# A change to a kernel

A Trainium2 kernel in raw Bass for eight cores. Each change is traced through the code before it is run; then its result is given, and at the end why.

## The inputs

The reference program's inputs, by name, type and shape, before any split over the cores:

~~~text
L0_attn_x: float32 [16, 2048, 1024]
L0_attn_ln1_w: float32 [1024]
L0_attn_ln1_b: float32 [1024]
L0_attn_in_proj_w: float32 [4256, 1024]
L0_attn_conv_w: float32 [2176, 4]
L0_attn_conv_b: float32 [2176]
L0_attn_dt_bias: float32 [32]
L0_attn_A_log: float32 [32]
L0_attn_D: float32 [32]
L0_attn_norm_w: float32 [2048]
L0_attn_out_proj_w: float32 [1024, 2048]
L0_attn_ln2_w: float32 [1024]
L0_attn_ln2_b: float32 [1024]
L0_attn_mlp_w1: float32 [4096, 1024]
L0_attn_mlp_b1: float32 [4096]
L0_attn_mlp_w2: float32 [1024, 4096]
L0_attn_mlp_b2: float32 [1024]
L0_ffn_W1: float32 [1024, 4096]
L0_ffn_b1: float32 [4096]
L0_ffn_quantum_phases: float32 [4096]
L0_ffn_quantum_weights_real: float32 [4096]
L0_ffn_quantum_weights_imag: float32 [4096]
L0_ffn_W2: float32 [4096, 1024]
L0_ffn_b2: float32 [1024]
~~~

## The kernel

This version passes the check below. Parts that the changes do not touch are left out, as marked.

~~~python
import math
import numpy as np
import concourse.bass as bass
import concourse.mybir as mybir
from concourse.bass_utils import run_bass_kernel_spmd
F32 = mybir.dt.float32
F16 = mybir.dt.float16
AF = mybir.ActivationFunctionType
ALU = mybir.AluOpType
D = 1024
DI = 2048
NPAIR = 16
DFF = 4096
LSEQ = 2048
T = 4096
TT = 512
NT = T // TT
EPS = 1e-5
NCORE = 8
NCH = 35
XW = 516
NSLOT = 5
KC = 32
KD = 40
MASKED = -30000.0
PI_HI = 3.140625
PI_LO = math.pi - 3.140625
RND = 12582912.0
PCOL = {}
# ... lines 30 to 35 left out
NPRM = _c
class Sem:
    def __init__(self, handle, name):
        self.h = handle
        self.name = name
        self.n = 0
class Prog:
    def __init__(self, nc):
        self.nc = nc
        self.q = {e: [] for e in ("pe", "act", "dve", "pool", "sp")}
        self.own = {e: self.sem("s_" + e) for e in ("pe", "act", "dve", "pool")}
        self.met = {}
    def sem(self, name):
        return Sem(self.nc.alloc_semaphore(name), name)
    def emit(self, e, fn, after=(), sem=None, amt=1, mark=True):
        need = {}
        for tok in after:
            if tok is None:
                continue
            s, v = tok
            if v > self.met.get((e, s.name), 0):
                need[s.name] = (s, v) if s.name not in need or need[s.name][1] < v else need[s.name]
        for s, v in need.values():
            self.met[(e, s.name)] = v
        tok = None
        if sem is None and mark:
            sem = self.own[e]
        if sem is not None:
            sem.n += amt
            tok = (sem, sem.n)
        self.q[e].append((tuple(need.values()), fn, sem, amt))
        return tok
    def dma(self, e, out, in_, after, sem):
        return self.emit(e, lambda g: g.dma_start(out=out, in_=in_), after, sem, 16)
    def finalize(self, blk):
        def runner(name):
            def body(eng):
                for waits, fn, sem, amt in self.q[name]:
                    for s, v in waits:
                        eng.wait_ge(s.h, v)
                    if fn is not None:
                        ins = fn(eng)
                        if sem is not None:
                            ins.then_inc(sem.h, amt)
            return body
        blk.tensor(runner("pe"))
# ... lines 82 to 86 left out
    def __init__(self, items):
        self.items = items
        self.i = 0
        self.hold = [() for _ in items]
    def take(self):
        for _ in self.items:
            k = self.i
            self.i = (self.i + 1) % len(self.items)
            if self.hold[k] is not None:
                after = self.hold[k]
                self.hold[k] = None
                return k, self.items[k], after
        raise AssertionError("ring empty")
    def put(self, k, *toks):
        assert self.hold[k] is None
        self.hold[k] = toks
def build_program():
    nc = bass.Bass("TRN2", target_bir_lowering=False)
    dram = lambda n, sh, dt, k="Internal": nc.dram_tensor(n, sh, dt, kind=k).ap()
    xin = dram("xin", [128, 8 * T], F32, "ExternalInput")
# ... lines 107 to 122 left out
    B = Prog(nc)
    sb = lambda n, sh, dt: nc.alloc_sbuf_tensor(n, sh, dt)
    actb = sb("actb", [128, 32 * TT], F16)
    zx = sb("zx", [128, 16 * TT + 18 * XW], F16)
    X = [sb(f"X{i}", [128, 8 * TT], F16) for i in range(4)]
    H = [sb(f"H{i}", [128, 8 * TT], F16) for i in range(2)]
    wslot = [sb(f"w{i}", [128, 2048], F16) for i in range(NSLOT)]
    L = sb("L", [128, 4096], F16)
    R = [sb(f"R{i}", [128, 512], F16) for i in range(2)]
    RE = [sb(f"RE{i}", [128, 512], F16) for i in range(2)]
# ... lines 133 to 143 left out
    mean = sb("mean", [128, 512], F32)
    rs = sb("rs", [128, 512], F32)
    r12 = sb("r12", [128, 512], F32)
# ... lines 147 to 158 left out
    sbar = sb("sbar", [128, 18 * 4], F16)
    dAb = sb("dA", [128, 64], F32)
    pbank = [nc.alloc_psum_tensor(f"pb{i}", [128, 512], F32) for i in range(8)]
    pf = [p[:, :] for p in pbank]
    ph = [p[:, :].bitcast(F16) for p in pbank]
    dense = Ring([0, 1, 2, 3])
    dering = Ring([4, 5])
    tuy = Ring([6, 7])
    P = lambda n, c=0: prm[:, PCOL[n][0] + c:PCOL[n][0] + c + 1]
    PW = lambda n: prm[:, PCOL[n][0]:PCOL[n][0] + PCOL[n][1]]
    px = lambda i, w=32: prx[:, 32 * i:32 * i + w]
    sbias, Kc = px(0), px(1)
    pxa, pxb, pxc, pxd = (rms[:, 32 * i:32 * i + 32] for i in range(4))
    hb2 = prx[:, 64:72]
    epsc = prx[:, 72:73]
    eps2c = prx[:, 73:74]
    onec = prx[:, 74:75]
    Aneg = prx[:, 75:76]
    zeroc = prx[:, 76:77]
    zc = lambda i: zx[:, i * TT:(i + 1) * TT]
    XS0 = 16 * TT
    xrow = lambda c, a, b: zx[:, XS0 + c * XW + a:XS0 + c * XW + b]
    xdat = lambda c: xrow(c, 4, XW)
    xs_all = zx[:, XS0:XS0 + 18 * XW].rearrange("p (c t) -> p c t", c=18)
    ch = lambda t, c: t[:, c * TT:(c + 1) * TT]
    def mm(out, lhsT, rhs, start, stop, after=(), mark=False, tp=None):
        return B.emit("pe", lambda e: e.matmul(out, lhsT, rhs, start=start, stop=stop, tile_position=tp),
                      after, mark=mark)
    def tr(out, in_, iden, after=(), mark=False):
        return B.emit("pe", lambda e: e.transpose(out, in_, iden), after, mark=mark)
    def act(out, in_, func, after=(), bias=0.0, scale=1.0):
        if func == AF.Copy or (func in (AF.Square, AF.Exp, AF.Silu) and isinstance(bias, float)):
            return B.emit("act", lambda e: e.activation(out, in_, func, scale=scale), after)
        return B.emit("act", lambda e: e.activation(out, in_, func, bias=bias, scale=scale), after)
    def ts(out, in_, s1, s2, o0, o1=None, after=()):
        if o1 is None:
            return B.emit("dve", lambda e: e.tensor_scalar(out, in_, s1, None, o0), after)
        return B.emit("dve", lambda e: e.tensor_scalar(out, in_, s1, s2, o0, o1), after)
    def tt(out, a, b, op, after=()):
        return B.emit("dve", lambda e: e.tensor_tensor(out, a, b, op), after)
    def stt(out, a, s, b, o0, o1, after=()):
        return B.emit("dve", lambda e: e.scalar_tensor_tensor(out, a, s, b, o0, o1), after)
    def cp(out, in_, after=(), eng="dve"):
        return B.emit(eng, lambda e: e.tensor_copy(out, in_), after)
    def fill(out, v, after=(), eng="dve"):
        return B.emit(eng, lambda e: e.memset(out, v), after)
    agenda = {}
    state = {"pos": 0}
    def at(pos, fn, *args):
        assert pos > state["pos"], (pos, state["pos"])
        agenda.setdefault(pos, []).append((fn, args))
    def tick():
        state["pos"] += 1
        for fn, args in agenda.pop(state["pos"], ()):
            fn(*args)
    g_c = B.sem("g_c")
    y_c = B.sem("y_c")
    y_c2 = B.sem("y_c2")
    t_prm = B.dma("sp", prm[:, :], c_prm, (), y_c)
    t_cst = B.dma("sp", iden32[:, :], c_iden[0:64, 0:64], (), y_c2)
    B.dma("pool", iden16[:, :], c_iden, (), g_c)
    t_id16 = B.dma("pool", neg[:, :], c_low, (), g_c)
    xsem = [B.sem(f"x_ld{i}") for i in range(4)]
    xfree = [()] * 4
    tok = {}
    def load_x(key, t, src, slot):
        assert xfree[slot] is not None
        tok[key] = B.dma("pool", X[slot][:, :], src, xfree[slot], xsem[slot])
        xfree[slot] = None
    ttile = lambda d, t: d[:, t * 8 * TT:(t + 1) * 8 * TT]
    load_x(("x", 1, 0), 0, ttile(xin, 0), 0)
    v_ones = fill(ones16[:, :], 1.0)
    fill(epsc, EPS)
    fill(eps2c, EPS * EPS)
    fill(onec, 1.0)
    fill(zeroc, 0.0)
    t_zero = fill(carry[:, :], 0.0)
    fill(sbar[:, :], 0.0)
    for buf in [BT2] + dxb:
        fill(buf[:, :], 0.0)
    t = ts(pxa, PW("th"), 1.0 / math.pi, RND, ALU.mult, ALU.add, (t_prm,))
    t = ts(pxa, pxa, -RND, None, ALU.add, after=(t,))
    t = stt(pxb, pxa, -PI_HI, PW("th"), ALU.mult, ALU.add, (t,))
    t = stt(pxb, pxa, -PI_LO, pxb, ALU.mult, ALU.add, (t,))
    t_r = t
    a1 = act(pxc, pxb, AF.Sin, (t_r,), scale=0.5)
# ... lines 245 to 254 left out
    t_prep = ts(hb2, PW("b2"), 0.5, None, ALU.mult)
    NUNIT = {"f1": 16, "f2": 16, "ip": 18, "op": 8, "m1": 16, "m2": 16}
# ... lines 257 to 288 left out
    def load_unit(after):
        i = wstate["next"]
        if i >= len(units):
            return
        wstate["next"] += 1
        k, u = units[i]
        s = i % NSLOT
        cols = min(2048, wsrc[k].shape[1] - u * 2048)
        sl = wslot[s][:, 0:cols]
        part = slice(u * 2048, u * 2048 + cols)
        if (k, u) in incache:
            loaded[i] = B.dma("sp", sl, cache[k][:, part], tuple(after) + tuple(incache[(k, u)]), wsem[s])
        else:
            loaded[i] = B.dma("pool", sl, wsrc[k][:, part], after, wcsem[s])
            incache[(k, u)] = (B.dma("sp", cache[k][:, part], sl, (loaded[i],), wbsem[s]),)
    def unit(k, u):
        i = wstate["use"]
        assert units[i] == (k, u), (units[i], k, u)
        wstate["use"] += 1
        return wslot[i % NSLOT], loaded[i], i
    def unit_done(i, t_pe):
        k, u = units[i]
        after = [t_pe]
        if i < 32:
            after += list(incache[(k, u)])
        load_unit(after)
    for _ in range(NSLOT):
        load_unit(())
    load_x(("x", 1, 1), 1, ttile(xin, 1), 1)
    for k in range(2):
        fill(RE[k][:, :], 0.0, eng="pool")
        t = fill(R[k][:, :], 0.0, eng="pool")
        B.dma("pool", R[k][KC:KD, :], c_neg, (t,), g_c)
    t = fill(L[:, :], 0.0, eng="pool")
    t_ind = B.dma("pool", L[0:KD, :], c_ind, (t,), g_c)
    csem = [B.sem(f"cast{i}") for i in range(2)]
    cast_i = [0]
    def cast_job(k, a, b):
        s = csem[cast_i[0] % 2]
        cast_i[0] += 1
        t_c = B.dma("pool", cache[k][:, a:b], wsrc[k][:, a:b], ((s, s.n),) if s.n else (), s)
        for u in range(a // 2048, (b + 2047) // 2048):
            incache[(k, u)] = incache.get((k, u), ()) + (t_c,)
    jobs = []
    for k in ("ip", "m1", "m2"):
        tot = wsrc[k].shape[1]
        jobs += [(k, a, min(a + 4096, tot)) for a in range(0, tot, 4096)]
    for j, job in enumerate(jobs):
        at(700 + 65 * j, cast_job, *job)
    opst = Ring([0, 1])
    opsem = [B.sem(f"op_ld{i}") for i in range(2)]
    opwb = [B.sem(f"op_wb{i}") for i in range(2)]
    opo = {}
    def op_load(j):
        a = j * 512
        k, _, after = opst.take()
        t_l = B.dma("pool", exd[k][:, :], wsrc["op"][:, a:a + 512], after, opsem[k])
        opo[j] = (k, t_l)
    def op_scale(j):
        a = j * 512
        k, t_l = opo[j]
        kc0 = (a // 128) % 16
        nwb = prm[:, PCOL["nw"][0] + kc0:PCOL["nw"][0] + kc0 + 4].unsqueeze(2).to_broadcast([128, 4, 128])
        t_v = tt(Gb[k][:, 0:512].rearrange("p (k m) -> p k m", k=4),
                 exd[k][:, :].rearrange("p (k m) -> p k m", k=4), nwb, ALU.mult,
                 (t_l, (opwb[k], opwb[k].n) if opwb[k].n else None))
        opst.put(k, t_v)
        t_w = B.dma("pool", cache["op"][:, a:a + 512], Gb[k][:, 0:512], (t_v,), opwb[k])
        u = a // 2048
        incache[("op", u)] = incache.get(("op", u), ()) + (t_w,)
    for j in range(32):
        at(1100 + 40 * j, op_load, j)
        at(1120 + 40 * j, op_scale, j)
    sqr = Ring(sqb)
    lntr = Ring(lnt)
    cvr = Ring(cvb)
    tmpr = Ring(tmpb)
    xrr = Ring(xrb)
    hfree = [(), ()]
    def ln_stats(key, src, ready, pos, d, ring, lag):
        st = {}
        def sums(c):
            if c == 0:
                st["s"] = ring.take()
                st["q"] = ring.take()
            ks, bs, af = st["s"]
            st["ts"] = mm(pf[bs], ones16[:, :], ch(src, c), c == 0, c == 7,
                          (af if c == 0 else ()) + (tok[ready(c)], v_ones), mark=(c == 7))
            k, buf, af = sqr.take()
            st[c] = (k, buf, act(buf[:, :], ch(src, c), AF.Square, af + (tok[ready(c)],)))
        def squares(c):
            kq, bq, af = st["q"]
            k, buf, t_a = st[c]
            t_p = mm(pf[bq], ones16[:, :], buf[:, :], c == 0, c == 7,
                     (af if c == 0 else ()) + (t_a,), mark=True)
            sqr.put(k, t_p)
            st["tq"] = t_p
        for c in range(8):
            at(pos + c * d, sums, c)
            at(pos + c * d + lag, squares, c)
        def moments():
            ks, bs, _ = st["s"]
            kq, bq, _ = st["q"]
            af = lnfree["m"]
            t_m = ts(mean[:, :], pf[bs], 1.0 / D, None, ALU.mult, after=(st["ts"],) + af)
            ring.put(ks, t_m)
            k, buf, af = lntr.take()
            t_2 = tt(buf[:, :], mean[:, :], mean[:, :], ALU.mult, (t_m,) + af)
            t_v = stt(buf[:, :], pf[bq], 1.0 / D, buf[:, :], ALU.mult, ALU.subtract, (st["tq"], t_2))
            ring.put(kq, t_v)
            st["var"] = (k, buf, t_v)
        at(pos + 7 * d + lag + 1, moments)
        def roots(both):
            k, buf, t_v = st["var"]
            t_a = act(rs[:, :], buf[:, :], AF.Ln, (t_v, t_prep), bias=epsc)
            if both:
                t_b = act(r12[:, :], buf[:, :], AF.Ln, bias=eps2c, scale=1.0 + EPS)
            t_a2 = act(rs[:, :], rs[:, :], AF.Exp, (t_a,), scale=-0.5)
            lntr.put(k, t_a2)
            tok[key] = (t_a2,)
            if both:
                t_b2 = act(r12[:, :], r12[:, :], AF.Exp, (t_b,), scale=-0.5)
                tok[key] = (t_a2, t_b2)
        return roots
    lnfree = {"m": ()}
    def ln_apply(key, src, kind, hi, pos, d, aff=None):
        st = {}
        out = H[hi]
        def part(c):
            if c == 0:
                assert hfree[hi] is not None
                st["hf"] = hfree[hi]
                hfree[hi] = None
            if c < 8:
                k, buf, af = lntr.take()
                st[c] = (k, buf, tt(buf[:, :], ch(src, c), mean[:, :], ALU.subtract, af + tok[key]))
            if c > 0:
                k, buf, t_1 = st[c - 1]
                if kind == 0:
                    t_h = tt(ch(out, c - 1), buf[:, :], rs[:, :], ALU.mult, (t_1,) + st["hf"])
                    lntr.put(k, t_h)
                else:
                    if kind == 1:
                        t_u = tt(ch(src, c - 1), buf[:, :], rs[:, :], ALU.mult, (t_1,))
                        tok[(key, "u", c - 1)] = t_u
                    t_2 = tt(buf[:, :], buf[:, :], (r12 if kind == 1 else rs)[:, :], ALU.mult, (t_1,))
                    t_h = act(ch(out, c - 1), buf[:, :], AF.Identity, (t_2,) + st["hf"],
                              bias=P(aff + "b", c - 1), scale=P(aff + "w", c - 1))
                    lntr.put(k, t_h)
                tok[(key, "h", c - 1)] = t_h
            if c == 8:
                lnfree["m"] = (t_h, t_1) if kind == 0 else (t_2,)
        for c in range(9):
            at(pos + c * d, part, c)
    strm = vtrm = cvr
    stsem = [B.sem(f"st{i}") for i in range(4)]
    osem = [B.sem(f"xo{i}") for i in range(2)]
    x2sem = [B.sem(f"x2_{i}") for i in range(2)]
    def f_phase(stage, tiles):
        pend = []
        def relu(item):
            ti, fc, k, buf, t_v = item
            dst = (actb[:, :], zx[:, 0:32 * TT])[ti][:, fc * TT:(fc + 1) * TT]
            t_r = ts(dst, buf[:, :], P("b1", fc), 0.0, ALU.add, ALU.max, (t_v,))
            vtrm.put(k, t_r)
            tok[("act", ti, fc)] = t_r
        for fc in range(32):
            if fc % 2 == 0:
                wb, t_w, ui = unit("f1", fc // 2)
            for ti, tl in enumerate(tiles):
                hi = f_h[(stage, tl)]
                kb, bk, af = dense.take()
                for kc in range(8):
                    o = (fc % 2) * 1024 + kc * 128
                    t_pe = mm(pf[bk], wb[:, o:o + 128], ch(H[hi], kc), kc == 0, kc == 7,
                              (af + (t_w,) if kc == 0 else ()) + (tok[(("lnf", stage, tl), "h", kc)],),
                              mark=(kc == 7))
                    tick()
                if fc == 31:
                    hfree[hi] = (t_pe,)
                ks, sbuf, af = strm.take()
                t_s = act(sbuf[:, :], pf[bk], AF.Sin, af + (t_pe, t_prep), bias=sbias[:, fc:fc + 1], scale=0.1)
                kv, vbuf, af = vtrm.take()
                t_v = stt(vbuf[:, :], sbuf[:, :], Kc[:, fc:fc + 1], pf[bk], ALU.mult, ALU.add, af + (t_s,))
                strm.put(ks, t_v)
                dense.put(kb, t_v)
                if pend:
                    relu(pend.pop())
                pend.append((ti, fc, kv, vbuf, t_v))
            if fc % 2 == 1:
                unit_done(ui, t_pe)
        relu(pend.pop())
        for dc in range(8):
            ua = unit("f2", 2 * dc)
            ub = unit("f2", 2 * dc + 1)
            for ti, tl in enumerate(tiles):
                src = (actb[:, :], zx[:, 0:32 * TT])[ti]
                kb, bk, af = dense.take()
                for kc in range(32):
                    wb, t_w, ui = (ua, ub)[kc // 16]
                    o = (kc % 16) * 128
                    t_pe = mm(pf[bk], wb[:, o:o + 128], src[:, kc * TT:(kc + 1) * TT], kc == 0, kc == 31,
                              (af if kc == 0 else ()) + (t_w, tok[("act", ti, kc)]),
                              mark=(kc in (15, 31)))
                    tick()
# ... lines 494 to 501 left out
                if stage == 1:
                    t_v = tt(ch(X[slot], dc), tb[:, :], ch(X[slot], dc), ALU.add, (t_a,))
                    tmpr.put(kt, t_v)
                    if dc == 7:
                        tok[("xd1", tl)] = B.dma("pool", ttile(xd1, tl), X[slot][:, :], (t_v,), stsem[slot])
                        xfree[slot] = (tok[("xd1", tl)],)
                else:
                    t_v = tt(tb[:, :], tb[:, :], ch(X[slot], dc), ALU.add, (t_a,))
                    o = tl * 8 * TT + dc * TT
                    t_o = B.dma("pool", xout[:, o:o + TT], tb[:, :], (t_v,), osem[kt])
                    tmpr.put(kt, t_o)
                    if dc == 7:
                        xfree[slot] = (t_v,)
        ipt["opdone"] = sdone["pe"] = (t_pe,)
    f_h = {}
    f_x = lambda stage, tl: (0, 1, 2, 3, 0, 1, 2, 1)[tl] if stage == 1 else (tl + 3) % 4
    m_x = lambda p: (p + 3) % 4
    def ln_f(stage, tl, hi, pos, apos, d=6, da=6, ring=tuy):
        f_h[(stage, tl)] = hi
        slot = f_x(stage, tl)
        key = ("lnf", stage, tl)
        roots = ln_stats(key, X[slot], lambda c: ("x", stage, tl), pos, d, ring, 9)
        at(pos + 7 * d + 22, roots, False)
        ln_apply(key, X[slot], 0, hi, apos, da)
    sdone = {"pe": (), "dve": (), "act": ()}
    scsem = B.sem("scr_st")
    llsem = B.sem("scr_ld")
    ipt = {}
    def ip_phase(p):
        for g in range(NCH):
# ... lines 532 to 534 left out
            for kc in range(8):
                o = (g % 2) * 1024 + kc * 128
                t_pe = mm(pf[bk], wb[:, o:o + 128], ch(H[1], kc), kc == 0, kc == 7,
                          (af + (t_w,) if kc == 0 else ()) + (tok[(("lnm", p), "h", kc)],),
                          mark=(kc == 7))
                tick()
            if g % 2 == 1 or g == NCH - 1:
                unit_done(ui, t_pe)
            if g == 0:
                t_e = ts(exd[0][0:64, :], pf[bk][0:64, :], P("dtb")[0:64, :], 80.0, ALU.add, ALU.min,
                         (t_pe,) + sdone["act"])
                ipt["dtr"] = t_e
            elif g == 1 or g == 2 or g % 2 == 1:
                c = 15 + g if g in (1, 2) else (g - 3) // 2
                t_e = act(xdat(c), pf[bk], AF.Copy, (t_pe,) + sdone["dve"])
                ipt[("raw", c)] = t_e
            else:
                t_e = act(zc((g - 4) // 2), pf[bk], AF.Silu, (t_pe,) + ipt["opdone"])
                ipt[("z", (g - 4) // 2)] = t_e
            dense.put(kb, t_e)
        hfree[1] = (t_pe,)
    def conv_pair(ca, cb, pos):
        st = {}
        def taps0():
            for c in (ca, cb):
                k, buf, af = cvr.take()
                t_a = act(buf[:, :], xrow(c, 1, 513), AF.Copy, af + (ipt["tail"], ipt[("raw", c)]), scale=P("cw", c * 4))
                st[c] = (k, buf, t_a)
                ipt[("tailout", c)] = cp(sbar[:, c * 4:c * 4 + 3], xrow(c, 513, 516), (ipt[("raw", c)], ipt["tail"]), "pool")
        def taps():
            for j in range(1, 4):
                for c in (ca, cb):
                    k, buf, t_1 = st[c]
                    st[c] = (k, buf, stt(buf[:, :], xrow(c, 1 + j, 513 + j), P("cw", c * 4 + j), buf[:, :],
                                         ALU.mult, ALU.add, (t_1,)))
        def out():
            for c in (ca, cb):
                k, buf, t_1 = st[c]
                t_a = act(xdat(c), buf[:, :], AF.Silu, (t_1, ipt[("tailout", c)]), bias=P("cb", c))
                cvr.put(k, t_a)
                ipt[("xs", c)] = t_a
        at(pos, taps0)
        at(pos + 5, taps)
        at(pos + 26, out)
    def ip_side(p):
        i0 = start[("IP", p)]
        def begin():
            if p % 4 == 0:
                ipt["tail"] = fill(xs_all[:, :, 1:4], 0.0, sdone["pe"] + sdone["dve"])
                if p > 0:
                    t_c = fill(carry[:, :], 0.0, sdone["pe"] + tuple(tok[("carry", i)] for i in range(NPAIR)))
                    for i in range(NPAIR):
                        tok[("carry", i)] = t_c
            else:
                ipt["tail"] = cp(xs_all[:, :, 1:4], sbar[:, :].rearrange("p (c t) -> p c t", c=18)[:, :, 0:3],
                                 sdone["pe"] + sdone["dve"] + (ipt[("tailout", 15)],))
        at(i0 + 1, begin)
        conv_pair(16, 17, i0 + 27)
        for j in range(8):
            conv_pair(2 * j, 2 * j + 1, i0 + 53 + 32 * j)
        dtv, wv, cum = exd[0], exd[1], exd[2]
        hi16 = Gb[0][0:64, 0:512]
        def softplus():
            t_a = act(dtv[0:64, :], dtv[0:64, :], AF.Exp, (ipt["dtr"],))
            ipt["dt"] = act(dtv[0:64, :], dtv[0:64, :], AF.Ln, (t_a,), bias=onec[0:64, :])
        def scans():
            t_a = ts(wv[0:64, :], dtv[0:64, :], Aneg[0:64, :], None, ALU.mult, after=(ipt["dt"],))
            for c in range(4):
                s = slice(c * 128, (c + 1) * 128)
                t_s = B.emit("dve", lambda e, s=s: e.tensor_tensor_scan(
                    cum[0:64, s], wv[0:64, s], zeroc[0:64, :].to_broadcast([64, 128]), 0.0, ALU.add, ALU.add), (t_a,))
            t_h = cp(hi16, cum[0:64, :], (t_s, incache[("op", 7)][-1], incache[("op", 7)][-2]) + sdone["pe"])
            c3 = cum[0:64, :].rearrange("p (c t) -> p c t", c=4)
            ipt["cq"] = tt(wv[0:64, :].rearrange("p (c t) -> p c t", c=4),
# ... lines 609 to 616 left out
            for m in range(2):
                dst = L[KC + 4 * m:KC + 4 * m + 4, :].rearrange("c (k h s) -> c k h s", k=2, h=16)
                for k in range(2):
                    ipt["L"] = B.dma("pool", dst[:, k], src[m, :, k], (t_st, t_ind) + sdone["pe"], llsem)
        def decay():
            ipt["cqe"] = act(wv[0:64, :], wv[0:64, :], AF.Exp, (ipt["cq"],), scale=P("lo")[0:64, :])
        def weights():
            ipt["w"] = tt(wv[0:64, :], wv[0:64, :], dtv[0:64, :], ALU.mult, (ipt["cqe"], ipt["dt"]))
        def turn():
            k, bk, af = tuy.take()
            for c in range(4):
                t_p = tr(pf[bk][:, c * 64:(c + 1) * 64], wv[0:64, c * 128:(c + 1) * 128], iden32[0:64, 0:64],
                         af + (ipt["w"], t_cst), mark=(c == 3))
            ipt["tok"] = cp(tok_dt[:, :], pf[bk][:, 0:256], (t_p,) + sdone["dve"])
            tuy.put(k, ipt["tok"])
        def scores():
# ... lines 633 to 637 left out
            t_v = ts(Sm[:, :], pf[bk], 0.5, None, ALU.mult, after=(t_p,))
            tuy.put(k, t_v)
            ipt["Sm"] = t_v
            k, bk, af = tuy.take()
            for c in range(4):
                o = c * 128
                t_p = tr(ph[bk][:, o:o + 128], xrow(16, 4 + o, 132 + o), iden16[:, :], af + (t_id16,), mark=(c == 3))
            t_v = cp(BT2[:, :].rearrange("p (c x) -> p c x", c=4)[:, :, 0:64],
                     ph[bk][:, 0:512].rearrange("p (c x) -> p c x", c=4)[:, :, 0:64], (t_p,) + sdone["pe"])
            t_v = cp(BT2[:, :].rearrange("p (c x) -> p c x", c=4)[:, :, 128:192],
                     ph[bk][:, 0:512].rearrange("p (c x) -> p c x", c=4)[:, :, 64:128], (t_p,) + sdone["pe"])
            tuy.put(k, t_v)
            ipt["BT2"] = t_v
        at(i0 + 11, softplus)
        at(i0 + 24, scans)
        at(i0 + 44, decay)
        at(i0 + 54, weights)
        at(i0 + 92, turn)
        at(i0 + 108, scores)
    exr = Ring(exd)
    Gr = Ring(Gb)
    Er = Ring(Eb)
    dxr = Ring(dxb)
    dxwr = Ring(dxwb)
    hcr = Ring(hcb)
    ytr = Ring(ytb)
    def padded(buf):
        v = buf[:, :].rearrange("p (c x) -> p c x", c=4)
        return v.rearrange("p c (h f) -> p c h f", f=64)[:, :, 0:3:2, :]
    def ssd_side(p, base, S):
# ... lines 668 to 686 left out
        def decays(i):
            s = ps[i]
            s["ex"] = []
            for j in range(2):
# ... lines 691 to 699 left out
                s["ex"].append((ke, ex, t_a))
        def decay_in(i):
            s = ps[i]
            k, bk, af = dering.take()
            t_p = mm(pf[bk], L[:, i * 256 + 64:i * 256 + 192], RE[i // 8][:, :], True, True, af, mark=True)
            ke, eb, afe = Er.take()
            t_a = act(eb[:, :], pf[bk], AF.Exp, (t_p,) + afe)
            s["dA"] = act(dAb[:, 4 * i:4 * i + 4], pf[bk].rearrange("p (c t) -> p c t", c=4)[:, :, 127], AF.Exp)
            dering.put(k, s["dA"])
            s["E"] = (ke, eb, t_a)
        def gates(i):
            s = ps[i]
            kg, gb, afg = Gr.take()
            for j in range(2):
                ke, ex, t_a = s["ex"][j]
                s["G"] = stt(gb[:, j * 512:(j + 1) * 512], ex[:, :], 1.0, Sm[:, :], ALU.min, ALU.mult,
                             (t_a, ipt["Sm"]) + afg)
                exr.put(ke, s["G"])
            s["Gb"] = (kg, gb)
            ke, eb, t_a = s["E"]
            s["C"] = tt(eb[:, :], eb[:, :], xdat(17), ALU.mult, (t_a, ipt[("xs", 17)]))
        def update(i):
            s = ps[i]
            k, bk, af = tuy.take()
# ... lines 724 to 740 left out
            s["hc"] = kh
        def outputs(i):
            s = ps[i]
            k, bk, af = tuy.take()
# ... lines 745 to 762 left out
            s["y"] = (ky, yb, t_y)
        def gate(i):
            s = ps[i]
            ky, yb, t_y = s["y"]
            t_g = tt(zc(i), yb[:, :], zc(i), ALU.mult, (t_y, ipt[("z", i)]))
            ytr.put(ky)
            tok[("g", i)] = t_g
            if i == NPAIR - 1:
                sdone["dve"] = (t_g,)
                sdone["pe"] = ((B.own["pe"], B.own["pe"].n),)
                sdone["act"] = ((B.own["act"], B.own["act"].n), t_g)
        for i in range(NPAIR + 1):
            b = base + i * S
            if i < NPAIR:
                at(b, turn_x, i)
                at(b + 1, decays, i)
                at(b + 14, decay_in, i)
            if i > 0:
                at(b + 9, outputs, i - 1)
            if i < NPAIR:
                at(b + 15, gates, i)
            if i > 0:
                at(b + 13, gate, i - 1)
            if i < NPAIR:
                at(b + 16, update, i)
        return base + NPAIR * S + 13
    def rms_side(base, S, pos):
        st = {}
        def square(i):
            if i == 0:
                st["b"] = dense.take()
            k, buf, af = sqr.take()
            st[i] = (k, buf, act(buf[:, :], zc(i), AF.Square, af + (tok[("g", i)],)))
        def total(i):
            k, buf, t_a = st[i]
            kb, bk, af = st["b"]
            t_p = mm(pf[bk], ones16[:, :], buf[:, :], i == 0, i == NPAIR - 1, (af if i == 0 else ()) + (t_a,), mark=True)
            sqr.put(k, t_p)
            st["t"] = t_p
        q = pos
        for i in range(NPAIR):
            q = max(q + 8, base + (i + 1) * S + 17)
            at(q, square, i)
            at(q + 11, total, i)
        def root():
            kb, bk, _ = st["b"]
            t_a = act(rms[:, :], pf[bk], AF.Ln, (st["t"], t_prep), bias=epsc, scale=1.0 / DI)
            dense.put(kb, t_a)
            tok["rms"] = act(rms[:, :], rms[:, :], AF.Exp, (t_a,), scale=-0.5)
        at(q + 14, root)
        return q + 15
# ... lines 814 to 831 left out
    def m_phase(p):
        slot = m_x(p)
        for fc in range(32):
# ... lines 835 to 849 left out
        def fetch(dc):
            k, buf, af = xrr.take()
            o = p * 8 * TT + dc * TT
            xq[dc] = (k, buf, B.dma("pool", buf[:, :], xd1[:, o:o + TT], af + (tok[("xd1", p)],), xrsem[k]))
        fetch(0)
        for dc in range(8):
# ... lines 856 to 877 left out
            tok[("xd2", p)] = tok.get(("xd2", p), ()) + (t_s,)
        xfree[slot] = (t_1,)
    def x1_again(p):
        xfree_s = m_x(p)
        assert xfree[xfree_s] is not None
        tok[("x1", p)] = B.dma("pool", X[xfree_s][:, :], ttile(xd1, p), xfree[xfree_s] + (tok[("xd1", p)],), xsem[xfree_s])
        xfree[xfree_s] = None
    def x2_load(tl):
        s = f_x(2, tl)
        assert xfree[s] is not None
        tok[("x", 2, tl)] = B.dma("pool", X[s][:, :], ttile(xd2, tl), xfree[s] + tok[("xd2", tl)], xsem[s])
        xfree[s] = None
    def ln_m(p, pos, rpos, apos, d=5, da=9):
        key = ("lnm", p)
        roots = ln_stats(key, X[m_x(p)], lambda c: ("x1", p), pos, d, tuy, 5)
        at(rpos, roots, True)
        ln_apply(key, X[m_x(p)], 1, 1, apos, da, "ln1")
    lp = start[("F", 1, (0, 1))]
    f_h[(1, 0)], f_h[(1, 1)] = 0, 1
    for tl in (0, 1):
        key = ("lnf", 1, tl)
        roots = ln_stats(key, X[tl], lambda c, tl=tl: ("x", 1, tl), 1, 2, tuy, 3)
        at(30, roots, False)
        ln_apply(key, X[tl], 0, tl, 31, 1)
        for q in range(60):
            for fn, args in agenda.pop(q, ()):
                fn(*args)
    for nxt, prev, hs in (((2, 3), (0, 1), (0, 1)), ((4, 5), (2, 3), (0, 1))):
        b = start[("F", 1, prev)]
        for j, tl in enumerate(nxt):
            at(b + 200 + 100 * j, load_x, ("x", 1, tl), tl, ttile(xin, tl), tl % 4)
            ln_f(1, tl, hs[j], b + 530 + 150 * j, b + 620 + 150 * j)
    b = start[("F", 1, (4, 5))]
    at(b + 150, x1_again, 0)
    at(b + 250, load_x, ("x", 1, 6), 6, ttile(xin, 6), 2)
    ln_m(0, b + 525, b + 590, b + 600, da=8)
    ln_f(1, 6, 0, b + 700, b + 790)
    b = start[("IP", 0)]
    at(b + 10, load_x, ("x", 1, 7), 7, ttile(xin, 7), 1)
    b = start[("F", 1, (6,))]
    ln_f(1, 7, 0, b + 300, b + 390, da=9, ring=dense)
    b = start[("F", 1, (7,))]
    at(b + 10, x1_again, 1)
    for p in range(NT):
        ip_side(p)
        mlike = ("F", 1, (7,)) if p == 0 else ("M", p - 1)
        b = start[mlike]
        if p == 0:
            base, S = start[("F", 1, (6,))] + 6, 56
        else:
            base, S = b + 6, 27
        ssd_side(p, base, S)
        q = rms_side(base, S, b + 262)
        o = start[("OP", p)]
        if p + 1 < NT:
            if p > 0:
                at(b + 20, x1_again, p + 1)
            ln_m(p + 1, b + 452, max(q + 1, b + 509), o + 3, d=6)
        else:
            f_h[(2, 0)] = 1
            at(b + 20, x2_load, 0)
            roots = ln_stats(("lnf", 2, 0), X[f_x(2, 0)], lambda c: ("x", 2, 0), b + 452, 6, tuy, 5)
            at(max(q + 1, b + 509), roots, False)
            ln_apply(("lnf", 2, 0), X[f_x(2, 0)], 0, 1, o + 3, 9)
        nx = o + 128
        key = ("ln2", p)
        st8 = ln_stats(key, X[m_x(p)], lambda c, p=p: ("v", p, c), o + 31, 16, dering, 9)
        at(nx + 34, st8, False)
        ln_apply(key, X[m_x(p)], 2, 0, nx + 40, 8, "ln2")
    b = start[("M", 7)]
    at(b + 5, x2_load, 1)
    at(b + 10, x2_load, 2)
    ln_f(2, 1, 1, b + 60, b + 130, da=9)
    ln_f(2, 2, 0, b + 300, b + 380, da=9)
    for nxt, prev in (((3, 4), (1, 2)), ((5, 6), (3, 4))):
        b = start[("F", 2, prev)]
        for j, tl in enumerate(nxt):
            at(b + 100 + 20 * j, x2_load, tl)
            ln_f(2, tl, 1 - j, b + 530 + 150 * j, b + 620 + 150 * j)
    b = start[("F", 2, (5, 6))]
    at(b + 100, x2_load, 7)
    ln_f(2, 7, 1, b + 530, b + 620)
    for phs in phases:
        assert state["pos"] == start[phs], (phs, state["pos"], start[phs])
# ... lines 962 to 974 left out
def pack_w(wm):
    nk = wm.shape[0] // 128
    nm = wm.shape[1] // 128
    return np.ascontiguousarray(wm.reshape(nk, 128, nm, 128).transpose(1, 2, 0, 3).reshape(128, -1), dtype=np.float32)
def fm_vec(v, nch):
    return np.asarray(v, np.float32).reshape(nch, 128).T
def make_inputs(I):
    f = lambda n: np.asarray(I[n], np.float32)
    wt = f("L0_attn_in_proj_w").T
    bcol, ccol, dcol = wt[:, 4096:4160], wt[:, 4160:4224], wt[:, 4224:4256]
    cols = [dcol[:, 0:16], dcol[:, 0:16], dcol[:, 16:32], dcol[:, 16:32]] * 2 + [bcol, bcol, ccol, ccol]
    for i in range(16):
        cols += [wt[:, 2048 + i * 128:2048 + (i + 1) * 128], wt[:, i * 128:(i + 1) * 128]]
    wip = np.concatenate(cols, 1)
    dup = lambda a: np.concatenate([a[0:2048], a[2048:2112], a[2048:2112], a[2112:2176], a[2112:2176]], 0)
    cw = dup(f("L0_attn_conv_w"))
    cb = dup(f("L0_attn_conv_b"))
    prm = np.zeros((128, NPRM), np.float32)
    def put(n, a):
        o, wd = PCOL[n]
        prm[:, o:o + wd] = a
    for n, src, k in [("ln1w", "L0_attn_ln1_w", 8), ("ln1b", "L0_attn_ln1_b", 8), ("ln2w", "L0_attn_ln2_w", 8),
                      ("ln2b", "L0_attn_ln2_b", 8), ("b1", "L0_ffn_b1", 32), ("b2", "L0_ffn_b2", 8),
                      ("th", "L0_ffn_quantum_phases", 32), ("wr", "L0_ffn_quantum_weights_real", 32),
# ... lines 999 to 1004 left out
    twice = lambda v: np.tile(np.concatenate([v[0:16], v[0:16], v[16:32], v[16:32]], 0), (2, 1))
# ... lines 1006 to 1031 left out
def unpack_out(res):
    outs = []
    for c in range(NCORE):
        o = np.asarray(res[c]["xout"]).reshape(128, NT, 8, TT).transpose(1, 3, 2, 0)
        outs.append(o.reshape(2, LSEQ, D))
    return np.concatenate(outs, 0).astype(np.float32)
def kernel(**inputs):
    in_maps = make_inputs(inputs)
    nc = build_program()
    res = run_bass_kernel_spmd(nc, in_maps, core_ids=list(range(NCORE)))
    return unpack_out(res.results)
~~~

## The check

Each version is built for the chip and then run in the instruction-level simulator with its race detector on. The run must end, and the outputs must be finite and agree with the reference within bounds. A version can fail by a data race, a semaphore race, a deadlock, NaN or inf, wrong values, a read of memory that it has not written, or a refusal by the build. The simulator fills memory that was never written with NaN and refuses most reads of bytes that still belong to an earlier tile.

## Change 1, to the kernel above

~~~diff
--- before.py
+++ after.py
@@ -162,8 +162,8 @@
     pf = [p[:, :] for p in pbank]
     ph = [p[:, :].bitcast(F16) for p in pbank]
     dense = Ring([0, 1, 2, 3])
-    dering = Ring([4, 5])
-    tuy = Ring([6, 7])
+    dering = Ring([4, 5, 6])
+    tuy = Ring([7])
     P = lambda n, c=0: prm[:, PCOL[n][0] + c:PCOL[n][0] + c + 1]
     PW = lambda n: prm[:, PCOL[n][0]:PCOL[n][0] + PCOL[n][1]]
     px = lambda i, w=32: prx[:, 32 * i:32 * i + w]
@@ -226,7 +226,12 @@
         tok[key] = B.dma("pool", X[slot][:, :], src, xfree[slot], xsem[slot])
         xfree[slot] = None
     ttile = lambda d, t: d[:, t * 8 * TT:(t + 1) * 8 * TT]
-    load_x(("x", 1, 0), 0, ttile(xin, 0), 0)
+    stage = [actb[:, i * 8192:(i + 1) * 8192].bitcast(F32) for i in range(2)]
+    xst = [B.sem(f"x_st{i}") for i in range(16)]
+    t_xst = {}
+    for tl in range(2):
+        for c in range(8):
+            t_xst[(tl, c)] = B.dma("sp", ch(stage[tl], c), ch(ttile(xin, tl), c), (), xst[tl * 8 + c])
     v_ones = fill(ones16[:, :], 1.0)
     fill(epsc, EPS)
     fill(eps2c, EPS * EPS)
@@ -314,7 +319,6 @@
         load_unit(after)
     for _ in range(NSLOT):
         load_unit(())
-    load_x(("x", 1, 1), 1, ttile(xin, 1), 1)
     for k in range(2):
         fill(RE[k][:, :], 0.0, eng="pool")
         t = fill(R[k][:, :], 0.0, eng="pool")
@@ -334,7 +338,7 @@
         tot = wsrc[k].shape[1]
         jobs += [(k, a, min(a + 4096, tot)) for a in range(0, tot, 4096)]
     for j, job in enumerate(jobs):
-        at(700 + 65 * j, cast_job, *job)
+        at(1030 + 140 * j, cast_job, *job)
     opst = Ring([0, 1])
     opsem = [B.sem(f"op_ld{i}") for i in range(2)]
     opwb = [B.sem(f"op_wb{i}") for i in range(2)]
@@ -357,8 +361,8 @@
         u = a // 2048
         incache[("op", u)] = incache.get(("op", u), ()) + (t_w,)
     for j in range(32):
-        at(1100 + 40 * j, op_load, j)
-        at(1120 + 40 * j, op_scale, j)
+        at(1100 + 55 * j, op_load, j)
+        at(1130 + 55 * j, op_scale, j)
     sqr = Ring(sqb)
     lntr = Ring(lnt)
     cvr = Ring(cvb)
@@ -389,28 +393,24 @@
         def moments():
             ks, bs, _ = st["s"]
             kq, bq, _ = st["q"]
-            af = lnfree["m"]
-            t_m = ts(mean[:, :], pf[bs], 1.0 / D, None, ALU.mult, after=(st["ts"],) + af)
+            t_m = ts(mean[:, :], pf[bs], 1.0 / D, None, ALU.mult, after=(st["ts"],) + lnfree["m"])
             ring.put(ks, t_m)
-            k, buf, af = lntr.take()
-            t_2 = tt(buf[:, :], mean[:, :], mean[:, :], ALU.mult, (t_m,) + af)
-            t_v = stt(buf[:, :], pf[bq], 1.0 / D, buf[:, :], ALU.mult, ALU.subtract, (st["tq"], t_2))
+            t_2 = tt(r12[:, :], mean[:, :], mean[:, :], ALU.mult, (t_m,) + lnfree["r"])
+            t_v = stt(r12[:, :], pf[bq], 1.0 / D, r12[:, :], ALU.mult, ALU.subtract, (st["tq"], t_2))
             ring.put(kq, t_v)
-            st["var"] = (k, buf, t_v)
+            st["var"] = t_v
         at(pos + 7 * d + lag + 1, moments)
         def roots(both):
-            k, buf, t_v = st["var"]
-            t_a = act(rs[:, :], buf[:, :], AF.Ln, (t_v, t_prep), bias=epsc)
+            t_a = act(rs[:, :], r12[:, :], AF.Ln, (st["var"], t_prep) + lnfree["m"], bias=epsc)
+            t_b = act(r12[:, :], r12[:, :], AF.Ln, bias=eps2c, scale=1.0 + EPS) if both else None
+            t_a = act(rs[:, :], rs[:, :], AF.Exp, (t_a,), scale=-0.5)
+            lnfree["r"] = (t_a,)
+            tok[key] = (t_a,)
             if both:
-                t_b = act(r12[:, :], buf[:, :], AF.Ln, bias=eps2c, scale=1.0 + EPS)
-            t_a2 = act(rs[:, :], rs[:, :], AF.Exp, (t_a,), scale=-0.5)
-            lntr.put(k, t_a2)
-            tok[key] = (t_a2,)
-            if both:
-                t_b2 = act(r12[:, :], r12[:, :], AF.Exp, (t_b,), scale=-0.5)
-                tok[key] = (t_a2, t_b2)
+                t_b = act(r12[:, :], r12[:, :], AF.Exp, (t_b,), scale=-0.5)
+                tok[key] = (t_a, t_b)
         return roots
-    lnfree = {"m": ()}
+    lnfree = {"m": (), "r": ()}
     def ln_apply(key, src, kind, hi, pos, d, aff=None):
         st = {}
         out = H[hi]
@@ -425,19 +425,19 @@
             if c > 0:
                 k, buf, t_1 = st[c - 1]
                 if kind == 0:
-                    t_h = tt(ch(out, c - 1), buf[:, :], rs[:, :], ALU.mult, (t_1,) + st["hf"])
+                    t_2 = t_h = tt(ch(out, c - 1), buf[:, :], rs[:, :], ALU.mult, (t_1,) + st["hf"])
                     lntr.put(k, t_h)
                 else:
-                    if kind == 1:
-                        t_u = tt(ch(src, c - 1), buf[:, :], rs[:, :], ALU.mult, (t_1,))
-                        tok[(key, "u", c - 1)] = t_u
-                    t_2 = tt(buf[:, :], buf[:, :], (r12 if kind == 1 else rs)[:, :], ALU.mult, (t_1,))
+                    t_2 = tt(buf[:, :], buf[:, :], (r12 if kind == 1 else rs)[:, :], ALU.mult, (t_1, st.get("u")))
                     t_h = act(ch(out, c - 1), buf[:, :], AF.Identity, (t_2,) + st["hf"],
                               bias=P(aff + "b", c - 1), scale=P(aff + "w", c - 1))
                     lntr.put(k, t_h)
                 tok[(key, "h", c - 1)] = t_h
+            if kind == 1 and c < 8:
+                k, buf, t_1 = st[c]
+                st["u"] = tok[(key, "u", c)] = tt(ch(src, c), buf[:, :], rs[:, :], ALU.mult, (t_1,))
             if c == 8:
-                lnfree["m"] = (t_h, t_1) if kind == 0 else (t_2,)
+                lnfree["m"] = (t_2,)
         for c in range(9):
             at(pos + c * d, part, c)
     strm = vtrm = cvr
@@ -452,10 +452,12 @@
             t_r = ts(dst, buf[:, :], P("b1", fc), 0.0, ALU.add, ALU.max, (t_v,))
             vtrm.put(k, t_r)
             tok[("act", ti, fc)] = t_r
-        for fc in range(32):
-            if fc % 2 == 0:
-                wb, t_w, ui = unit("f1", fc // 2)
-            for ti, tl in enumerate(tiles):
+        uu = {}
+        last = len(tiles) - 1
+        for fc, ti, tl in ((4 * q + j, ti, tl) for q in range(8) for ti, tl in enumerate(tiles) for j in range(4)):
+                if fc // 2 not in uu:
+                    uu[fc // 2] = unit("f1", fc // 2)
+                wb, t_w, ui = uu[fc // 2]
                 hi = f_h[(stage, tl)]
                 kb, bk, af = dense.take()
                 for kc in range(8):
@@ -475,8 +477,8 @@
                 if pend:
                     relu(pend.pop())
                 pend.append((ti, fc, kv, vbuf, t_v))
-            if fc % 2 == 1:
-                unit_done(ui, t_pe)
+                if ti == last and fc % 2 == 1:
+                    unit_done(ui, t_pe)
         relu(pend.pop())
         for dc in range(8):
             ua = unit("f2", 2 * dc)
@@ -516,7 +518,7 @@
     f_h = {}
     f_x = lambda stage, tl: (0, 1, 2, 3, 0, 1, 2, 1)[tl] if stage == 1 else (tl + 3) % 4
     m_x = lambda p: (p + 3) % 4
-    def ln_f(stage, tl, hi, pos, apos, d=6, da=6, ring=tuy):
+    def ln_f(stage, tl, hi, pos, apos, d=6, da=6, ring=dering):
         f_h[(stage, tl)] = hi
         slot = f_x(stage, tl)
         key = ("lnf", stage, tl)
@@ -544,13 +546,13 @@
                 t_e = ts(exd[0][0:64, :], pf[bk][0:64, :], P("dtb")[0:64, :], 80.0, ALU.add, ALU.min,
                          (t_pe,) + sdone["act"])
                 ipt["dtr"] = t_e
-            elif g == 1 or g == 2 or g % 2 == 1:
-                c = 15 + g if g in (1, 2) else (g - 3) // 2
+            elif g < 19:
+                c = 15 + g if g in (1, 2) else g - 3
                 t_e = act(xdat(c), pf[bk], AF.Copy, (t_pe,) + sdone["dve"])
                 ipt[("raw", c)] = t_e
             else:
-                t_e = act(zc((g - 4) // 2), pf[bk], AF.Silu, (t_pe,) + ipt["opdone"])
-                ipt[("z", (g - 4) // 2)] = t_e
+                t_e = act(zc(g - 19), pf[bk], AF.Silu, (t_pe,) + ipt["opdone"])
+                ipt[("z", g - 19)] = t_e
             dense.put(kb, t_e)
         hfree[1] = (t_pe,)
     def conv_pair(ca, cb, pos):
@@ -558,7 +560,8 @@
         def taps0():
             for c in (ca, cb):
                 k, buf, af = cvr.take()
-                t_a = act(buf[:, :], xrow(c, 1, 513), AF.Copy, af + (ipt["tail"], ipt[("raw", c)]), scale=P("cw", c * 4))
+                t_a = B.emit("pool", lambda e, o=buf[:, :], i=xrow(c, 1, 513), k=P("cw", c * 4): e.tensor_scalar(
+                    o, i, k, None, ALU.mult), af + (ipt["tail"], ipt[("raw", c)], t_prm))
                 st[c] = (k, buf, t_a)
                 ipt[("tailout", c)] = cp(sbar[:, c * 4:c * 4 + 3], xrow(c, 513, 516), (ipt[("raw", c)], ipt["tail"]), "pool")
         def taps():
@@ -574,8 +577,8 @@
                 cvr.put(k, t_a)
                 ipt[("xs", c)] = t_a
         at(pos, taps0)
-        at(pos + 5, taps)
-        at(pos + 26, out)
+        at(pos + 8, taps)
+        at(pos + 32, out)
     def ip_side(p):
         i0 = start[("IP", p)]
         def begin():
@@ -589,9 +592,9 @@
                 ipt["tail"] = cp(xs_all[:, :, 1:4], sbar[:, :].rearrange("p (c t) -> p c t", c=18)[:, :, 0:3],
                                  sdone["pe"] + sdone["dve"] + (ipt[("tailout", 15)],))
         at(i0 + 1, begin)
-        conv_pair(16, 17, i0 + 27)
+        conv_pair(16, 17, i0 + 36)
         for j in range(8):
-            conv_pair(2 * j, 2 * j + 1, i0 + 53 + 32 * j)
+            conv_pair(2 * j, 2 * j + 1, i0 + 80 + 26 * j)
         dtv, wv, cum = exd[0], exd[1], exd[2]
         hi16 = Gb[0][0:64, 0:512]
         def softplus():
@@ -649,10 +652,10 @@
             tuy.put(k, t_v)
             ipt["BT2"] = t_v
         at(i0 + 11, softplus)
-        at(i0 + 24, scans)
-        at(i0 + 44, decay)
-        at(i0 + 54, weights)
-        at(i0 + 92, turn)
+        at(i0 + 22, scans)
+        at(i0 + 60, decay)
+        at(i0 + 72, weights)
+        at(i0 + 95, turn)
         at(i0 + 108, scores)
     exr = Ring(exd)
     Gr = Ring(Gb)
@@ -776,15 +779,15 @@
             if i < NPAIR:
                 at(b, turn_x, i)
                 at(b + 1, decays, i)
-                at(b + 14, decay_in, i)
+                at(b + 2, decay_in, i)
             if i > 0:
-                at(b + 9, outputs, i - 1)
+                at(b + 10, outputs, i - 1)
             if i < NPAIR:
-                at(b + 15, gates, i)
+                at(b + 17, gates, i)
             if i > 0:
-                at(b + 13, gate, i - 1)
+                at(b + 14, gate, i - 1)
             if i < NPAIR:
-                at(b + 16, update, i)
+                at(b + 19, update, i)
         return base + NPAIR * S + 13
     def rms_side(base, S, pos):
         st = {}
@@ -889,14 +892,17 @@
         xfree[s] = None
     def ln_m(p, pos, rpos, apos, d=5, da=9):
         key = ("lnm", p)
-        roots = ln_stats(key, X[m_x(p)], lambda c: ("x1", p), pos, d, tuy, 5)
+        roots = ln_stats(key, X[m_x(p)], lambda c: ("x1", p), pos, d, dering, 9)
         at(rpos, roots, True)
         ln_apply(key, X[m_x(p)], 1, 1, apos, da, "ln1")
     lp = start[("F", 1, (0, 1))]
     f_h[(1, 0)], f_h[(1, 1)] = 0, 1
     for tl in (0, 1):
+        for c in range(8):
+            tok[("x0", tl, c)] = act(ch(X[tl], c), ch(stage[tl], c), AF.Copy, (t_xst[(tl, c)],))
+        xfree[tl] = None
         key = ("lnf", 1, tl)
-        roots = ln_stats(key, X[tl], lambda c, tl=tl: ("x", 1, tl), 1, 2, tuy, 3)
+        roots = ln_stats(key, X[tl], lambda c, tl=tl: ("x0", tl, c), 1, 2, dering, 3)
         at(30, roots, False)
         ln_apply(key, X[tl], 0, tl, 31, 1)
         for q in range(60):
@@ -918,6 +924,7 @@
     ln_f(1, 7, 0, b + 300, b + 390, da=9, ring=dense)
     b = start[("F", 1, (7,))]
     at(b + 10, x1_again, 1)
+    ln_m(1, b + 440, b + 500, start[("OP", 0)] + 3)
     for p in range(NT):
         ip_side(p)
         mlike = ("F", 1, (7,)) if p == 0 else ("M", p - 1)
@@ -929,21 +936,20 @@
         ssd_side(p, base, S)
         q = rms_side(base, S, b + 262)
         o = start[("OP", p)]
-        if p + 1 < NT:
-            if p > 0:
-                at(b + 20, x1_again, p + 1)
-            ln_m(p + 1, b + 452, max(q + 1, b + 509), o + 3, d=6)
-        else:
+        if 0 < p < NT - 1:
+            at(start[("M", p - 2)] + 20 if p > 1 else start[("OP", 0)] + 5, x1_again, p + 1)
+            ln_m(p + 1, start[("IP", p)] + 170, b + 425, b + 438, d=6)
+        elif p == NT - 1:
             f_h[(2, 0)] = 1
-            at(b + 20, x2_load, 0)
-            roots = ln_stats(("lnf", 2, 0), X[f_x(2, 0)], lambda c: ("x", 2, 0), b + 452, 6, tuy, 5)
-            at(max(q + 1, b + 509), roots, False)
-            ln_apply(("lnf", 2, 0), X[f_x(2, 0)], 0, 1, o + 3, 9)
+            at(start[("M", p - 2)] + 20, x2_load, 0)
+            roots = ln_stats(("lnf", 2, 0), X[f_x(2, 0)], lambda c: ("x", 2, 0), start[("IP", p)] + 170, 6, dering, 9)
+            at(b + 425, roots, False)
+            ln_apply(("lnf", 2, 0), X[f_x(2, 0)], 0, 1, b + 438, 9)
         nx = o + 128
         key = ("ln2", p)
-        st8 = ln_stats(key, X[m_x(p)], lambda c, p=p: ("v", p, c), o + 31, 16, dering, 9)
+        st8 = ln_stats(key, X[m_x(p)], lambda c, p=p: ("v", p, c), o + 26, 16, dering, 9)
         at(nx + 34, st8, False)
-        ln_apply(key, X[m_x(p)], 2, 0, nx + 40, 8, "ln2")
+        ln_apply(key, X[m_x(p)], 2, 0, nx + 66, 11, "ln2")
     b = start[("M", 7)]
     at(b + 5, x2_load, 1)
     at(b + 10, x2_load, 2)
@@ -983,9 +989,7 @@
     wt = f("L0_attn_in_proj_w").T
     bcol, ccol, dcol = wt[:, 4096:4160], wt[:, 4160:4224], wt[:, 4224:4256]
     cols = [dcol[:, 0:16], dcol[:, 0:16], dcol[:, 16:32], dcol[:, 16:32]] * 2 + [bcol, bcol, ccol, ccol]
-    for i in range(16):
-        cols += [wt[:, 2048 + i * 128:2048 + (i + 1) * 128], wt[:, i * 128:(i + 1) * 128]]
-    wip = np.concatenate(cols, 1)
+    wip = np.concatenate(cols + [wt[:, 2048:4096], wt[:, 0:2048]], 1)
     dup = lambda a: np.concatenate([a[0:2048], a[2048:2112], a[2048:2112], a[2112:2176], a[2112:2176]], 0)
     cw = dup(f("L0_attn_conv_w"))
     cb = dup(f("L0_attn_conv_b"))
~~~

### Trace

**Step 1. Inventory.**
- Rings: `dering` becomes banks 4, 5, 6; `tuy` becomes bank 7.
- First loads: tiles 0 and 1 go as F32 into `actb` by 16 SP DMAs, semaphores `x_st0..15`.
- `load_x(("x",1,1),…)` is gone. Casts run at 1030+140j, `op_load` at 1100+55j, `op_scale` at 1130+55j.
- `moments`/`roots`: the variance is held in `r12` instead of an `lnt` buffer, with new `lnfree["r"]`.
- `ln_apply`: the `u` product moves; `lnfree["m"]` becomes `(t_2,)`.
- `f_phase`: groups of four `fc` per tile, units in `uu`.
- `ip_phase`/`make_inputs`: x columns first, then z.
- `conv_pair`: tap 0 on pool; offsets 8 and 32; spacing 26.
- `ip_side`, `ssd_side`, `ln_m`, `x1_again`, `x2_load` and ln2 positions move. Prologue copies `stage` to X on ACT.

**Step 2. Staging.** `actb` has 16384 F16 columns; each `stage[i]` is 8192 F16 = 4096 F32 = 8 chunks of 512. Each DMA has its own semaphore, and the copy waits for its 16, the full count that the Trainium skill's DMA page requires. Can `relu` overwrite `actb` early? It waits `t_v`, which waits `t_s` on ACT, issued after all 16 copies. The ACT counter closes this, since that queue is strict FIFO. X readers wait `tok[("x0",tl,c)]`. Residual lines of `f_phase` are left out; the printed add waits `t_a`, a later ACT token.

**Step 3. `r12` as variance.** Writer: `t_2 = tt(r12…, (t_m,) + lnfree["r"])`. Earlier ACT readers finish before the Exp token in `lnfree["r"]`. In the `both` case the last Exp on `r12` comes after that token; is it covered? `t_m` waits `lnfree["m"]`, an apply `t_2` that follows `tok[key]`, including `t_b`. This holds only if no moments come between another norm's moments and its apply. Phase lengths are 1024 (pair F), 512 (single F, M), 280 (IP), 128 (OP).
- `ln_m(0)`: moments b+570, apply to b+664; next moments b+752.
- `ln_m(1)`: moments F7+485, apply OP0+3 to +75; ln2(0) moments OP0+148.
- p=1: ln2(0) apply IP1+66 to +154; `ln_m(2)` moments IP1+222, apply M0+438 to +486; ln2(1) moments OP1+148.
- p=7: moments IP7+222, apply M6+438 to +510, ln2 later.

No interleaving appears. On ACT, `t_b` rewrites `r12` in place right after the Ln that reads it. This is write-after-read with no wait between the two, but it is likely accepted. `roots` writes `rs` after `lnfree["m"]`.

**Step 4. `ln_apply`, kind 1.** Part 0: difference, then `u` for 0. Part 1: difference for 1, then `t_2` on buffer 0 waits `st["u"]` of chunk 0, then `u` for 1. Part 8: `t_2` for 7 waits `u` 7. So `(t_2,)` covers `rs`, `r12` and `mean`. Kind 2 gives `st.get("u")` = None, which `emit` skips. Two `lnt` buffers are live, as before.

**Step 5. `f_phase`.** q=0: units 0 and 1 are taken on tile 0 and used again on tile 1; unit 0 is released at tile 1, fc=1, after all its reads. q=7 releases 14 and 15. Two of five slots are held and load order stays 0, 1, 2. `hfree` at fc=31 is set per tile after its last read. Ticks are unchanged.

**Step 6. IP order.** Weights: chunks 0 to 2 unchanged, 3 to 18 are x, 19 to 34 are z. Code: `c = g - 3`, `zc(g - 19)`, 16 each. Raw 2j+1 is issued just after tick 16j+40; `conv_pair` runs at 80+26j, so 80>40 at j=0, 158>88 at j=3, 262>152 at j=7. Pair (16,17): 36>24. `turn` at 95 follows `weights` at 72, and `scores` at 108 follows output 68.

**Step 7. Does `cvr` run empty?** Pair j+1 takes at +26 and pair j gives back at +32, so four buffers are held. The size of `cvb` is left out. The old code bounds it: pair 7 held two from IP0+277 to +303, that is F6+23, while `f_phase` at F6+16 held the pending item, `sbuf` and `vbuf`. Five buffers were live at once without "ring empty", so four fit. The new last pair ends at F6+14, when `f_phase` holds three at most.

**Step 8. Pool tap.** Operands are SBUF only, legal for GpSimd; `prm` is covered by the added `t_prm`. Tap 0 waits tail and raw; the first DVE tap waits its token; `out` overwrites `xdat` after the last tap and `tailout`. The next `begin` waits `sdone["dve"]`, hence these reads. Could pool compute behind pool DMAs lock up? Every wait names a token emitted earlier, so one serial order satisfies all queues.

**Step 9. Bank rings.** Stats hold two of `dering`, leaving one for decays. `ln_m(1)` at F7+440 starts after SSD, which ends at F7+404. ln2 ends at IP+20 before `ln_m` at IP+170. `tuy` has one bank: `turn` and both halves of `scores` put before the next take. The puts in `turn_x`, `update` and `outputs` are left out, so whether any bank is kept across calls cannot be read.

**Step 10. SSD.** `decay_in(i)` at b+2 now precedes `outputs(i-1)` at b+10, so two `Er` entries may be live; the size of `Eb` and the put are left out. `gates` at 17 precedes `update` at 19, and `outputs` at S+10=37 follows. `gate(15)` at 16S+14 precedes `square(15)` at 16S+17.

**Step 11. X slots.** `x1_again(2)`: slot 1 at OP0+5, freed by F7. `x1_again(3)`: slot 2 at M0+20, freed by F6. `x1_again(4)`: slot 3 at M1+20, freed by M0. `x1_again(7)`: slot 2 at M4+20, freed by M3. `x2_load(0)`: slot 3 at M5+20, freed by M4. H[1] at M(p-1)+438 is free since IP(p).

**Step 12. Cast timing.** The nine ip jobs end at 2150, before IP0 at 3072. The op scales end at 2835, before `exd` and `Gb` are reused at 3072. m1 ends at 3270 and m2 at 4390, before M0 at 4784. ln2's `sums(c)` at OP+26+16c follows iteration c, which ends at 16+16c; the token line is left out.

**Step 13. Weighing.** No printed line yields a fault. The riskiest new access is the DVE write of `r12` after kind 1, closed by `t_m` waiting `lnfree["m"]`. What remains open is the unseen `tuy` and `Er` holds, where a build assertion would be the first failure. The forecast is a pass.

Verdict before the run: it passes the check (chance of passing: 80 in 100).

### Result

The version passed the check. It also gave the right result on a Trainium2 chip.

## Why change 1 passed

A near version failed with a semaphore race:

~~~text
SemaphoreRace: Activation (I-23143) waits for semaphore $111 x_st0 >= 16, which can be met by SP (I-38469) (incremented it to 16) and also by SP (I-38477) (incremented it to 32): on hardware the wait may pass after either.
~~~

From that version to this one:

~~~diff
--- before.py
+++ after.py
@@ -228,9 +228,9 @@
     ttile = lambda d, t: d[:, t * 8 * TT:(t + 1) * 8 * TT]
     stage = [actb[:, i * 8192:(i + 1) * 8192].bitcast(F32) for i in range(2)]
-    xst = [B.sem(f"x_st{i}") for i in range(8)]
+    xst = [B.sem(f"x_st{i}") for i in range(16)]
     t_xst = {}
     for tl in range(2):
         for c in range(8):
-            t_xst[(tl, c)] = B.dma("sp", ch(stage[tl], c), ch(ttile(xin, tl), c), (), xst[c])
+            t_xst[(tl, c)] = B.dma("sp", ch(stage[tl], c), ch(ttile(xin, tl), c), (), xst[tl * 8 + c])
     v_ones = fill(ones16[:, :], 1.0)
     fill(epsc, EPS)
~~~

The easiest place to break was the new staged load: 16 SP DMAs issued with `after=()`, each followed by an ACT copy that waits for one chunk. The line that keeps it right is `xst = [B.sem(f"x_st{i}") for i in range(16)]`, used as `xst[tl * 8 + c]`. Each semaphore then has a single incrementer, so a count of 16 can only mean that this chunk has landed.

The near version had eight semaphores and used `xst[c]`. Chunk c of tile 0 and chunk c of tile 1 both added 16 to it, with nothing between them. The message shows this pair on `x_st0`: SP I-38469 takes it to 16, SP I-38477 to 32, while Activation I-23143 waits for 16. The deciding rule is in the message, and the Trainium skill's DMA page gives the hardware reason: each transfer posts its 16 as separate engine completions, and two DMAs in flight on one semaphore can fill the count before the first has fully landed.

The rewritten variance in `r12` also holds: `t_m` waits `lnfree["m"]`, the last `t_2`, which follows `tok[key]` with `t_b` in it.

The trace in hindsight. The forecast was right. Step 2 decided it: "Each DMA has its own semaphore, and the copy waits for its 16" names the property whose loss failed the near version.

Step 7's "that is F6+23" is confirmed: F6 follows IP0 directly, so 303 − 280 = 23. Recounts of `stage` (8192 F16 = 4096 F32) and of raw 2j+1 at 16j+40 also hold. Step 3 has one false number: it ends the apply of `ln_m(2)` at M0+486, which uses the `d=6` of the statistics. The apply keeps the default `da=9`, so it ends at 438 + 8·9 = M0+510. That is still before OP1 at M0+512 and the next moments at OP1+148, so the conclusion of no interleaving stands.

Steps 9 and 10 rested on left-out lines of `turn_x`, `update` and `outputs`, and on the unseen size of `Eb`. The passing build settles both: no "ring empty" was raised.

To carry over. When a load is split into several DMAs issued without waits between them, check that no two in flight increment the same semaphore if anything waits for a count below their total.
